# A change to a kernel

A Trainium2 kernel in Tile. Each change is traced through the code before it is run; then its result is given, and at the end why.

## The inputs

From the reference program:

~~~python
kernel_name = 'mk_hybrid_d2_jaxref_r4_2a8d07'
~~~

The reference program's inputs, by name, type and shape:

~~~text
L0_attn_a_x: float32 [2, 2048, 256]
L0_attn_a_W_in: float32 [256, 512]
L0_attn_a_W_xproj: float32 [256, 128]
L0_attn_a_W_dt: float32 [64, 256]
L0_attn_a_b_dt: float32 [256]
L0_attn_a_W_out: float32 [256, 256]
L0_attn_a_b_out: float32 [256]
L0_attn_a_W_res: float32 [256, 32]
L0_attn_a_A_log: float32 [16]
L0_attn_b_attn_W: float32 [256, 512]
L0_attn_b_attn_b: float32 [512]
L0_attn_b_freq_W: float32 [512, 64]
L0_attn_b_freq_b: float32 [64]
L0_attn_b_out_W: float32 [128, 256]
L0_attn_b_out_b: float32 [256]
L0_attn_b_proj_W: float32 [256, 256]
L0_attn_b_proj_b: float32 [256]
L0_attn_b_identity: float32 [256]
L0_ffn_slot_init: float32 [64, 256]
L0_ffn_w1: float32 [512, 128]
L0_ffn_b1: float32 [128]
L0_ffn_w2: float32 [128, 64]
L0_ffn_b2: float32 [64]
L0_ffn_tau: float32 [1]
L0_ffn_Wih: float32 [768, 256]
L0_ffn_Whh: float32 [768, 256]
L0_ffn_bih: float32 [768]
L0_ffn_bhh: float32 [768]
L0_ffn_wq: float32 [256, 64]
L0_ffn_bq: float32 [64]
L0_ffn_wk: float32 [256, 64]
L0_ffn_bk: float32 [64]
L0_ffn_wv: float32 [256, 256]
L0_ffn_bv: float32 [256]
L0_ffn_ln_g: float32 [256]
L0_ffn_ln_b: float32 [256]
L0_ffn_wvp: float32 [256, 256]
L0_ffn_bvp: float32 [256]
L0_ffn_wo: float32 [256, 256]
L0_ffn_bo: float32 [256]
L1_attn_a_W_in: float32 [1024, 256]
L1_attn_a_conv_w: float32 [512, 4]
L1_attn_a_conv_b: float32 [512]
L1_attn_a_k_ssm: float32 [512, 1024]
L1_attn_a_D_skip: float32 [512]
L1_attn_a_W_out: float32 [256, 512]
L1_attn_b_Wq: float32 [256, 256]
L1_attn_b_Wk: float32 [256, 256]
L1_attn_b_Wv: float32 [256, 256]
L1_attn_b_Wo: float32 [256, 256]
L1_ffn_W1: float32 [1024, 256]
L1_ffn_b1: float32 [1024]
L1_ffn_W2: float32 [256, 1024]
L1_ffn_b2: float32 [256]
~~~

## The kernel

This version passes the check below. Parts that the changes do not touch are left out, as marked.

~~~python
import math
from contextlib import ExitStack
import concourse.bass as bass
import concourse.tile as tile
from concourse import mybir
from concourse.bass import ds
from concourse.masks import make_causal_mask, make_identity
from concourse._compat import with_exitstack
F32 = mybir.dt.float32
AF = mybir.ActivationFunctionType
ALU = mybir.AluOpType
AX = mybir.AxisListType
PSUM = bass.MemoryType.PSUM
DRAM = bass.MemoryType.DRAM
P = 128
B, S, D = 2, 2048, 256
NT = B * S
NI = NT // P
NB = S // P
CH = 512
NCH = NT // CH
LN_EPS = 1e-5
N = 16
TS = 16
SUBS = 4
CSCALE = 2.0**30
SMALL = 1e-10
MAG_EPS = 1e-8
LN10 = math.log(10.0)
LOG_EXP = "natural_log_exp_and_others"
MAGIC = 12582912.0
TWO_PI_HI = 6.28125
TWO_PI_LO = 2.0 * math.pi - TWO_PI_HI
PI_BELOW = 3.1415925
L_CONV = 1024
TOEP = L_CONV + P
KREV = 1280
MASKED = -1e30
BF16 = mybir.dt.bfloat16
HALF = P // 2
GROUPS = 32
TG = 16
F32R = mybir.dt.float32r
def new(pool, shape, name, **kw):
    return pool.tile(list(shape), F32, name=name, tag=name, **kw)
class Kernel:
    def __init__(self, tc, ins):
        self.tc, self.nc, self.a = tc, tc.nc, ins
    def constants(self, pool):
        nc = self.nc
        self.ident = new(pool, [P, P], "ident")
        make_identity(nc, self.ident)
        self.ones1 = new(pool, [1, P], "ones1")
        nc.vector.memset(self.ones1, 1.0)
    def load(self, pool, name, shape=None, pat=None, eng=None, **kw):
        ap = self.a[name]
        if pat is not None:
            ap = ap.rearrange(pat, **kw)
        t = new(pool, shape or ap.shape, "w_" + name)
        (eng or self.nc.sync).dma_start(out=t, in_=ap)
        return t
    def load_row(self, pool, name):
        return self.load(pool, name, pat="(o n) -> o n", o=1)
    def load_cols(self, pool, name):
        n = self.a[name].shape[0]
        p = min(n, P)
        t = new(pool, [p, n // p], "w_" + name)
        with self.nc.allow_non_contiguous_dma(reason="a short vector"):
            self.nc.sync.dma_start(out=t, in_=self.a[name].rearrange("(k p) -> p k", p=p))
        return t
    def load_bcast(self, pool, name, parts=P):
        n = self.a[name].shape[0]
        t = new(pool, [parts, n], "w_" + name)
        self.nc.sync.dma_start(
            out=t, in_=self.a[name].rearrange("(o n) -> o n", o=1).to_broadcast([parts, n])
        )
        return t
    def rsqrt(self, pool, out, v, name):
        nc = self.nc
        y = new(pool, v.shape, name + "_y")
        nc.scalar.activation(y, v, AF.Sqrt)
        nc.vector.reciprocal(y, y)
        w = new(pool, v.shape, name + "_w")
        nc.vector.tensor_tensor(w, v, y, ALU.mult)
        nc.vector.tensor_tensor(w, w, y, ALU.mult)
        nc.vector.tensor_scalar(w, w, -0.5, 1.5, ALU.mult, ALU.add)
        nc.vector.tensor_tensor(out, y, w, ALU.mult)
    def norm_transpose(self, pool, psum, src, tiles, xT, xtok=None, lo=None):
        nc = self.nc
        G = min(8, len(tiles))
# ... lines 91 to 120 left out
    def add_to_x(self, i, ps):
        self.nc.vector.tensor_tensor(self.x[:, i, :], self.x[:, i, :], ps, ALU.add)
    def scan_tables(self, zs, dtd, dxd, tabd):
        tc, nc = self.tc, self.nc
        with ExitStack() as c:
            wp = c.enter_context(tc.tile_pool(name="sa_w", bufs=1))
            tp = c.enter_context(tc.tile_pool(name="sa_t", bufs=2))
            lp = c.enter_context(tc.tile_pool(name="sa_ln", bufs=3))
            xp = c.enter_context(tc.tile_pool(name="sa_x", bufs=16))
            pp = c.enter_context(tc.tile_pool(name="sa_ps", bufs=4, space=PSUM))
            pt = c.enter_context(tc.tile_pool(name="sa_pt", bufs=2, space=PSUM))
# ... lines 132 to 136 left out
            hp = c.enter_context(tc.tile_pool(name="sa_h", bufs=2))
            zero = new(wp, [4, TG * 64], "sa_zero")
            nc.vector.memset(zero, 0.0)
            for d in (dtd, dxd):
                nc.sync.dma_start(out=d[:, NT : NT + TG, :].rearrange("r t j -> r (t j)"), in_=zero)
            def src(i):
                t = new(xp, [P, D], "sa_xi")
                nc.sync.dma_start(out=t, in_=self.a["x"][i * P : (i + 1) * P, :])
                return t
# ... lines 146 to 197 left out
        nc.scalar.activation(e, ps, AF.Abs, bias=bias)
        nc.scalar.activation(e, e, AF.Exp, scale=-1.0)
# ... lines 200 to 213 left out
    def scan(self, y, dtd, dxd, tabd):
        tc, nc = self.tc, self.nc
        V, A, G = nc.vector, nc.scalar, nc.gpsimd
        J, TURN = 64, TG * GROUPS
        with ExitStack() as c:
            cp = c.enter_context(tc.tile_pool(name="sc_c", bufs=1))
            wp = c.enter_context(tc.tile_pool(name="sc_w", bufs=2))
            yp = c.enter_context(tc.tile_pool(name="sc_y", bufs=2))
            pp = c.enter_context(tc.tile_pool(name="sc_ps", bufs=1, space=PSUM))
            py = c.enter_context(tc.tile_pool(name="sc_py", bufs=2, space=PSUM))
            pa = c.enter_context(tc.tile_pool(name="sc_pa", bufs=1, space=PSUM))
# ... lines 225 to 304 left out
            def load(t0, j):
                tc_, ng, dx, cs = tg[j]
                for d, t in ((dtd, ng), (dxd, dx)):
                    for b in range(B):
                        ap = d[:, ds(t0 + b * S, TG), :].rearrange("r t j -> r (t j)")
                        nc.sync.dma_start(
                            out=t[b * 64 : (b + 1) * 64].rearrange("p t j -> p (t j)"),
                            in_=ap.unsqueeze(0).to_broadcast([16, 4, TG * J]),
                        )
            def rows(t0, j):
                A.copy(tg[j][0], tabs[:, :, ds(t0, TG)])
            def picked(j, k2):
                V.tensor_tensor(
                    tg[j][3][:, k2], tg[j][0][:, 2 + k2, :].unsqueeze(2).to_broadcast([P, TG, 8]),
                    pick.rearrange("p b r -> p (b r)").unsqueeze(1).to_broadcast([P, TG, 8]), ALU.mult,
                )
            def decay(j, s0, n, what):
                ng = tg[j][1][:, s0 : s0 + n]
                if what == 0:
                    A.activation(ng, ng, AF.Exp, scale=aneg)
                else:
                    A.activation(ng, ng, AF.Identity, scale=0.125, bias=-0.125)
            def drive(j, k, k2, o):
                A.activation(
                    bx[o][:, k2], tg[j][2][:, k], AF.Identity, scale=tg[j][0][:, k2, k : k + 1],
                    bias=0.0 if k2 else SMALL,
                )
# ... lines 332 to 411 left out
            def project(g, k, yps):
                for k2 in range(2):
                    nc.tensor.matmul(
                        yps[:, k, :], hist[g][:, k, k2], tg[g][3][:, k2, k], start=k2 == 0, stop=k2 == 1
                    )
            def outputs(t0, yps):
                ys = new(yp, [J, B, 4, TG], "ys")
                V.tensor_copy(ys, yps.rearrange("p t (b r) -> p b r t", b=B))
                for r in range(4):
                    nc.sync.dma_start(
                        out=yv[(r % 2) * J : (r % 2 + 1) * J, r // 2, :, ds(t0, TG)], in_=ys[:, :, r]
                    )
# ... lines 424 to 439 left out
                        def act_gap(k):
                            for k2 in range(2):
                                if k + 1 < TG:
                                    drive(j, k + 1, k2, (k + 1) % 2)
                                else:
                                    drive(nxt, 0, k2, 0)
                            if k == 1:
                                rows(iv + (g + 1) * TG, nxt)
                            if 3 <= k < 11:
                                decay(nxt, (k - 3) // 2 * 4, 4, (k - 3) % 2)
                        def dve_gap(k):
                            if k == 1 and late is not None:
                                outputs(*late)
                            if k in (3, 4):
                                picked(nxt, k - 3)
                        for k in range(TG):
                            def before():
                                if k:
                                    project(j, k - 1, yps)
                                elif late is not None:
                                    project(1 - j, TG - 1, late[1])
# ... lines 461 to 464 left out
    def sublayer_a(self):
        tc, nc = self.tc, self.nc
        with ExitStack() as c:
            dp = c.enter_context(tc.tile_pool(name="a_dram", bufs=1, space=DRAM))
            kp = c.enter_context(tc.tile_pool(name="a_keep", bufs=1))
            tabd = dp.tile([96, NT], F32, name="tabd", tag="tabd")
            dtd = dp.tile([4, NT + TG, 64], F32, name="dtd", tag="dtd")
            dxd = dp.tile([4, NT + TG, 64], F32, name="dxd", tag="dxd")
# ... lines 473 to 480 left out
            pp = c.enter_context(tc.tile_pool(name="a_ps", bufs=4, space=PSUM))
# ... lines 482 to 489 left out
    def open_x(self):
        self.x = new(self.xpool(), [P, NI, D], "x")
    def load_x(self, src):
        xv = src.rearrange("(i p) d -> p i d", p=P)
        for i in range(0, NI, 4):
            self.nc.sync.dma_start(out=self.x[:, i : i + 4, :], in_=xv[:, i : i + 4, :])
    def router_weights(self, pool):
        tc, nc = self.tc, self.nc
        V, A = nc.vector, nc.scalar
# ... lines 499 to 516 left out
        with tc.tile_pool(name="rw_t", bufs=1) as tp, tc.tile_pool(name="rw_ps", bufs=1, space=PSUM) as pp:
# ... lines 518 to 553 left out
    def router(self):
        tc, nc = self.tc, self.nc
        V, A = nc.vector, nc.scalar
        w = self.r
        with ExitStack() as c:
            kp = c.enter_context(tc.tile_pool(name="r_k", bufs=1))
            lp = c.enter_context(tc.tile_pool(name="r_ln", bufs=3))
            tp = c.enter_context(tc.tile_pool(name="r_t", bufs=2))
            pt = c.enter_context(tc.tile_pool(name="r_pt", bufs=2, space=PSUM))
            pp = c.enter_context(tc.tile_pool(name="r_ps", bufs=3, space=PSUM))
            pa = c.enter_context(tc.tile_pool(name="r_pa", bufs=1, space=PSUM))
# ... lines 565 to 627 left out
    def transposed(self, pool, pt, t, name):
        ps = new(pt, [P, 2, P], "ps_tr")
        for k in range(2):
            self.nc.tensor.transpose(ps[:, k, :], t[:, k * P : (k + 1) * P], self.ident)
        out = new(pool, [P, 2, P], name)
        self.nc.vector.tensor_copy(out, ps)
        return out
    def slots(self, tp, pp, pt, si_ps):
        nc = self.nc
        V, A = nc.vector, nc.scalar
        w = self.r
        slot = w["slot"]
        def product(lhs, rhs, n, bias=None, n0=0):
            ps = new(pp, [P, CH], "ps")
            o = ps[:, :n]
            if bias is not None:
                nc.tensor.matmul(o, self.ones1, bias, start=True, stop=False)
            for k in range(2):
                nc.tensor.matmul(
                    o, lhs[:, k, :], rhs[:, k, n0 : n0 + n], start=bias is None and k == 0, stop=k == 1
                )
            return o
# ... lines 650 to 690 left out
        ps = new(pt, [P, P], "ps_tr")
# ... lines 692 to 702 left out
        ve = new(tp, [P, 1], "s_ve")
# ... lines 704 to 716 left out
    def bias_rows(self, pool, row, name, n):
        nc = self.nc
        V = nc.vector
        t = pool.tile([P, n], BF16, name=name, tag=name)
# ... lines 721 to 723 left out
        for k in range(3):
            piece = pool.tile([1, n], BF16, name=f"{name}_{k}", tag=f"{name}_{k}")
# ... lines 726 to 730 left out
    def sublayer_b(self):
        tc, nc = self.tc, self.nc
        V, A, G = nc.vector, nc.scalar, nc.gpsimd
        TURN, H = 1.0 / (2.0 * math.pi), 64
        with ExitStack() as c:
            kp = c.enter_context(tc.tile_pool(name="b_k", bufs=1))
# ... lines 737 to 740 left out
            ones_b = kp.tile([P, P], BF16, name="b_ones", tag="b_ones")
            V.memset(ones_b, 1.0)
            total = new(kp, [P, 2, H], "b_sum")
            V.tensor_reduce(
                total[:, 0], self.ident.rearrange("p (a j) -> p j a", a=2), AX.X, ALU.add,
            )
            V.tensor_copy(total[:, 1], total[:, 0])
            total = total.rearrange("p a j -> p (a j)")
            fb = new(kp, [P, 1], "b_fb")
            for half in range(2):
                nc.sync.dma_start(
                    out=fb[half * H : (half + 1) * H, :],
                    in_=self.a["B_freq_b"].rearrange("(p o) -> p o", o=1),
# ... lines 754 to 757 left out
            def before_first(k):
                n = 2**k
                G.tensor_copy(ab[k % 2][:H, :, 0:n], front[:H, 1:2].unsqueeze(2).to_broadcast([H, B, n]))
            def put(k, b, t, w, ps, move):
                n = 2**k
                wa = min(w, S - n - t)
                if wa > 0:
                    move(0, ab[k % 2][:H, b, t + n : t + n + wa], ps[:H, :wa])
                move(1, ab[k % 2][H:, b, t : t + w], ps[H:, :w])
            with ExitStack() as c2:
                lp = c2.enter_context(tc.tile_pool(name="b_ln", bufs=3))
                xp = c2.enter_context(tc.tile_pool(name="b_x", bufs=1))
                pt = c2.enter_context(tc.tile_pool(name="b_pt", bufs=2, space=PSUM))
                pp = c2.enter_context(tc.tile_pool(name="b_ps", bufs=4, space=PSUM))
# ... lines 772 to 776 left out
                with nc.allow_non_contiguous_dma(reason="short vectors"):
                    for j, ap in enumerate((self.a["B_attn_b"][0:D], self.a["B_identity"], self.a["B_out_b"])):
                        nc.sync.dma_start(out=cols[:, :, j], in_=ap.rearrange("(k p) -> p k", p=P))
                ft = new(xp, [P, 2, 2, H], "b_ft")
                for half in range(2):
# ... lines 782 to 785 left out
                def product(out, lhsT, rhs):
                    for k in range(2):
                        nc.tensor.matmul(out, lhsT(k), rhs(k), start=k == 0, stop=k == 1)
                def turned(w):
                    t = new(xp, [P, 2, P], "b_wT", bufs=2)
                    ps = new(pt, [P, 2, 2, P], "ps_tr")
                    for k in range(2):
                        nc.tensor.transpose(ps[:, 0, k, :], w[:, k * P : (k + 1) * P], self.ident)
                    A.copy(t, ps[:, 0])
                    return t
                w0 = new(xp, [P, 2, P], "b_w0")
                for src, dst in ((aw[:, 0, 0:D], w0[:, 0]), (aw[:, 1, 0:D], w0[:, 1]), (ow, wz[:, D:])):
                    t = turned(src)
                    ps = new(pp, [P, CH], "ps")
                    product(ps[:, :P], lambda k: t[:, k], ftk)
# ... lines 801 to 814 left out
                for ch in range(NCH):
                    ps = new(pp, [P, CH], "ps")
                    product(ps, lambda k: w0[:, k], lambda k: xT[:, k, ch * CH : (ch + 1) * CH])
                    def move(half, out, in_):
                        rows = slice(half * H, (half + 1) * H)
                        if half:
                            V.tensor_scalar(out, in_, front[rows, 0:1], None, ALU.add)
                        else:
                            A.activation(out, in_, AF.Identity, bias=front[rows, 0:1])
                    put(0, ch // 4, ch % 4 * CH, CH, ps, move)
                for i in range(NI):
                    ps = new(pp, [P, CH], "ps")
                    for k in range(2):
                        nc.tensor.matmul(
                            ps[:, :D], xT[:, k, i * P : (i + 1) * P], aw[:, k, D:], start=k == 0, stop=False
                        )
                    nc.tensor.matmul(ps[:, :D], ones_b, bv, start=False, stop=True)
                    V.tensor_copy(v[:, i, :], ps[:, :D])
            tp = c.enter_context(tc.tile_pool(name="b_t", bufs=3))
            yp = c.enter_context(tc.tile_pool(name="b_y", bufs=12))
            pf = c.enter_context(tc.tile_pool(name="b_pf", bufs=2, space=PSUM))
            pz = c.enter_context(tc.tile_pool(name="b_pz", bufs=4, space=PSUM))
            px = c.enter_context(tc.tile_pool(name="b_px", bufs=2, space=PSUM))
            c.enter_context(tc.manual_schedule(engines={mybir.EngineType.PE}))
            def phases(k, t0, b):
                f = new(pf, [P, CH], "ps_f")
                nc.tensor.matmul(f, total, ab[k % 2][:, b, t0 : t0 + CH], start=True, stop=True)
                return self.sine(tp, f, fb)
            def level(k, t0, b, sc):
                last, out = k == LEVELS - 1, []
                wide = D if last else 3 * P
                for j0 in range(0, 4, 2):
                    mx, zs = new(tp, [P, 2], "b_mx"), []
                    for j in (j0, j0 + 1):
                        z = new(pz, [P, 3 * P], "ps_z")
                        nc.tensor.matmul(
                            z[:, :wide], sc[:, j * P : (j + 1) * P], wz[:, :wide], start=True, stop=False
                        )
                        nc.tensor.matmul(z[:, :wide], ones_b, bz[:, :wide], start=False, stop=True)
                        V.tensor_reduce(
                            mx[:, j - j0 : j - j0 + 1], z[:, 0:D], AX.X, ALU.max, apply_absolute_value=True
                        )
                        zs.append((b * NB + t0 // P + j, z))
                    V.tensor_scalar(mx, mx, 1e-6, None, ALU.add)
                    V.reciprocal(mx, mx)
                    for j, (i, z) in enumerate(zs):
                        if last:
                            y = new(yp, [P, D], "b_y")
                            V.scalar_tensor_tensor(y, z[:, 0:D], mx[:, j : j + 1], v[:, i, :], ALU.mult, ALU.mult)
                        else:
                            y = new(yp, [P, P], "b_abt")
                            A.activation(y, z[:, D:], AF.Copy, scale=mx[:, j : j + 1])
                        out.append(y)
                return out
            def turn_ab(k, t0, b, ys):
                for j0 in range(0, 4, 2):
                    ps = new(px, [P, D], "ps_x")
                    for j in range(2):
                        nc.tensor.transpose(ps[:, j * P : (j + 1) * P], ys[j0 + j], self.ident)
                    put(
                        k + 1, b, t0 + j0 * P, 2 * P, ps,
                        lambda half, out, in_: A.copy(out, in_) if half else V.tensor_copy(out, in_),
                    )
            def turn_y(y):
                ps = new(px, [P, D], "ps_x")
                for k in range(2):
                    nc.tensor.transpose(ps[:, k * P : (k + 1) * P], y[:, k * P : (k + 1) * P], self.ident)
                yT = new(yp, [P, 2, P], "b_yT")
                A.copy(yT.rearrange("p k t -> p (k t)"), ps)
                return yT
            def project(i, yT):
                ps = new(px, [P, D], "ps_x")
                for k in range(2):
                    nc.tensor.matmul(ps, yT[:, k], pw[:, k], start=k == 0, stop=False)
                nc.tensor.matmul(ps, ones_b, pb, start=False, stop=True)
                self.add_to_x(i, ps)
            LEVELS = S.bit_length() - 1
            todo = [(k, t0, b) for k in range(LEVELS) for t0 in range(S - CH, -1, -CH) for b in range(B)]
            ahead = [phases(*todo[0]), phases(*todo[1])]
            done, ready = None, []
            def turns():
                for args in ready:
                    project(*args)
                del ready[:]
                if done is not None:
                    (k, t0, b), ys = done
                    if k < LEVELS - 1:
                        turn_ab(k, t0, b, ys)
                    else:
                        ready.extend((b * NB + t0 // P + j, turn_y(y)) for j, y in enumerate(ys))
            for g, what in enumerate(todo):
                if what[1:] == (S - CH, 0) and what[0] < LEVELS - 1:
                    before_first(what[0] + 1)
                if g + 2 < len(todo):
                    ahead.append(phases(*todo[g + 2]))
                ys = level(*what, ahead[g])
                turns()
# ... lines 912 to 915 left out
    def sine(self, pool, f, bias):
        nc = self.nc
        V, A = nc.vector, nc.scalar
        u = new(pool, [P, CH], "sn_u")
        A.activation(u, f, AF.Identity, bias=bias)
        k = new(pool, [P, CH], "sn_k")
        V.tensor_scalar(k, u, MAGIC, None, ALU.add)
        V.scalar_tensor_tensor(u, k, MAGIC, u, ALU.subtract, ALU.subtract)
        A.activation(u, u, AF.Sin, scale=-2.0 * PI_BELOW)
        return u
    def sublayer_c(self):
        tc, nc = self.tc, self.nc
        V, A, G = nc.vector, nc.scalar, nc.gpsimd
        E, TAPS = 4, L_CONV // P
        Q = P // 4
        W = L_CONV + P + P - Q
        with ExitStack() as c:
            dp = c.enter_context(tc.tile_pool(name="c_dram", bufs=1, space=DRAM))
            yd = dp.tile([E * P, NB, B, P], F32, name="c_yd", tag="c_yd")
            xd = dp.tile([E * P, NT], F32, name="c_xd", tag="c_xd")
            kp = c.enter_context(tc.tile_pool(name="c_k", bufs=1))
# ... lines 937 to 945 left out
            kb = c.enter_context(tc.tile_pool(name="c_kb", bufs=3))
            kr = self.a["C_krev"]
            def kernels(e, g):
                t = new(kb, [P, 4, W], "toep")
                for r in range(2):
                    first = kr.offset + (e * P + 4 * g + 2 * r) * KREV
                    (nc.scalar if r else nc.sync).dma_start(
                        out=t[r * (P - Q) : r * (P - Q) + Q, 2 * r : 2 * r + 2],
                        in_=bass.AP(kr.tensor, first, [[1, Q], [KREV, 2], [1, W]]),
# ... lines 955 to 959 left out
                A.copy(b[0 : 2 * Q, :, 3 * Q : W], b[2 * Q : P, :, Q : W - 2 * Q])
                return t
            with tc.tile_pool(name="c_ln", bufs=2) as lp, tc.tile_pool(name="c_pl", bufs=2, space=PSUM) as pl:
                self.norm_transpose(lp, pl, lambda i: self.x[:, i, :], list(range(NI)), xT)
            tp = c.enter_context(tc.tile_pool(name="c_t", bufs=2))
            xp = c.enter_context(tc.tile_pool(name="c_xin", bufs=3))
            pp = c.enter_context(tc.tile_pool(name="c_ps", bufs=2, space=PSUM))
            pt = c.enter_context(tc.tile_pool(name="c_pt", bufs=1, space=PSUM))
            pc = c.enter_context(tc.tile_pool(name="c_pc", bufs=2, space=PSUM))
            po = c.enter_context(tc.tile_pool(name="c_po", bufs=1, space=PSUM))
            c.enter_context(tc.manual_schedule(engines={mybir.EngineType.PE}))
            last = [None]
            def produce(e, ch):
# ... lines 973 to 977 left out
                if i0 == 0:
                    V.memset(xin[:, 0:3], 0.0)
                else:
                    V.tensor_copy(xin[:, 0:3], last[0][:, CH : CH + 3])
                A.copy(xin[:, 3:], ps)
# ... lines 983 to 989 left out
                G.dma_start(out=xd[e * P : (e + 1) * P, cs], in_=xs)
                return e, ch, xs
            def turn(e, ch, xs):
                b, i0 = ch // 4, ch % 4 * 4
                ps = new(pt, [P, 4, P], "ps_t")
                for j in range(4):
                    nc.tensor.transpose(ps[:, j, :], xs[:, j * P : (j + 1) * P], self.ident)
                V.tensor_copy(
                    xring[e % 2][:, :, TAPS + i0 : TAPS + i0 + 4, b], ps.rearrange("p j c -> p c j")
                )
            def convolve(e, g, t, ps):
                x = xring[e % 2]
                for m in range(TAPS + 1):
                    for j in range(4):
                        lo = L_CONV - m * P + j // 2 * (P - Q)
                        nc.tensor.matmul(
                            ps[j * 32 : (j + 1) * 32, g % 4, :],
                            x[:, 4 * g + j, TAPS - m : TAPS - m + NB, :].rearrange("p i b -> p (i b)"),
                            t[:, j, lo : lo + P], start=m == 0, stop=m == TAPS,
                        )
            def leave(e, g, ps):
                ys = new(tp, [P, 4, P], "c_ys")
                A.copy(ys, ps[:, :, ::-1])
                rows = slice(e * P + 4 * g, e * P + 4 * g + 16)
                A.dma_start(out=yd[rows].rearrange("(s j) i b t -> (j i b) s t", j=4), in_=ys)
            def finish(e, ch):
# ... lines 1016 to 1026 left out
                V.tensor_tensor(yc, yc, sz, ALU.mult)
                return e, ch, yc
            def project(e, ch, yc):
                for j0 in range(0, 4, 2):
                    ps = new(po, [P, 2, D], "ps_o")
                    for j in (j0, j0 + 1):
                        nc.tensor.matmul(
                            ps[:, j - j0], yc[:, j * P : (j + 1) * P], wo[:, e, :], start=True, stop=True
                        )
                    i = ch * 4 + j0
                    V.tensor_tensor(self.x[:, i : i + 2, :], self.x[:, i : i + 2, :], ps, ALU.add)
            due = []
            def later(step, *todo):
                for f, args in due:
                    f(*args)
                due[:] = [(step, a) for a in todo]
            for ch in range(NCH):
                t = produce(0, ch)
# ... lines 1045 to 1067 left out
    def ternary_weights(self, pool):
        tc, nc = self.tc, self.nc
        V = nc.vector
        w = self.f = {}
        w["b1"] = self.load_cols(pool, "G_b1")
        w["ones"] = pool.tile([P, P], BF16, name="t_onesb", tag="t_onesb")
        V.memset(w["ones"], 1.0)
        with tc.tile_pool(name="t_t", bufs=1) as tp, tc.tile_pool(name="t_ps", bufs=1, space=PSUM) as pp:
            ones = new(tp, [P, P], "t_ones")
            V.memset(ones, 1.0)
            for n in ("W1T", "W2T"):
                t3 = self.load(tp, "G_" + n, pat="(k p) n -> p k n", p=P)
                w[n] = pool.tile(list(t3.shape), F32R, name="t_" + n, tag="t_" + n)
                t = t3.rearrange("p k n -> p (k n)")
                sm = new(tp, [P, 1], "t_sm")
                V.tensor_reduce(sm, t, AX.X, ALU.add, apply_absolute_value=True)
                ps = new(pp, [P, 1], "t_tot")
                nc.tensor.matmul(ps, ones, sm, start=True, stop=True)
                g = new(tp, [P, 1], "t_g")
                V.tensor_scalar(g, ps, 1.0 / (P * t.shape[1]), 1e-5, ALU.mult, ALU.add)
                V.reciprocal(g, g)
                V.tensor_scalar(t, t, g, MAGIC, ALU.mult, ALU.add)
                V.tensor_scalar(t, t, MAGIC, 1.0, ALU.subtract, ALU.min)
                V.tensor_scalar(w[n].rearrange("p k n -> p (k n)"), t, -1.0, None, ALU.max)
            w["b2"] = self.bias_rows(pool, self.load_row(tp, "G_b2"), "t_b2", D)
    def feed_forward(self, out=None):
        tc, nc = self.tc, self.nc
        V, A = nc.vector, nc.scalar
        w = self.f
        FF = 8
        r32 = lambda pool, shape, name: pool.tile(list(shape), F32R, name=name, tag=name)
        with ExitStack() as c:
            kp = c.enter_context(tc.tile_pool(name="f_k", bufs=1))
            lp = c.enter_context(tc.tile_pool(name="f_ln", bufs=3))
            tp = c.enter_context(tc.tile_pool(name="f_t", bufs=4))
            hp = c.enter_context(tc.tile_pool(name="f_h", bufs=2))
            pt = c.enter_context(tc.tile_pool(name="f_pt", bufs=2, space=PSUM))
            pp = c.enter_context(tc.tile_pool(name="f_ps", bufs=4, space=PSUM))
            po = c.enter_context(tc.tile_pool(name="f_po", bufs=2, space=PSUM))
            xT = [r32(kp, [P, 2, NT], f"f_xT{s}") for s in range(2)]
            self.norm_transpose(lp, pt, lambda i: self.x[:, i, :], list(range(NI)), xT[0], lo=xT[1])
            for ch in range(NCH):
                hT = [r32(hp, [P, FF, CH], f"f_hT{s}") for s in range(2)]
                for f in range(FF):
                    ps = new(pp, [P, CH], "ps")
# ... lines 1113 to 1121 left out
                for j in range(4):
                    i = ch * 4 + j
                    ps = new(po, [P, D], "ps_o")
                    for f in range(FF):
                        for s in range(2):
                            nc.tensor.matmul(
                                ps, hT[s][:, f, j * P : (j + 1) * P], w["W2T"][:, f, :],
                                start=f + s == 0, stop=False,
                            )
                    nc.tensor.matmul(ps, w["ones"], w["b2"], start=False, stop=True)
                    self.add_to_x(i, ps)
                    if out is not None:
                        nc.sync.dma_start(out=out[i * P : (i + 1) * P, :], in_=self.x[:, i, :])
    def split(self, pool, x, hi, lo, eng=None):
        self.nc.scalar.copy(hi, x)
        (eng or self.nc.vector).tensor_tensor(lo, x, hi.bitcast(F32), ALU.subtract)
    def attention_inputs(self, qd, kd, vd):
        tc, nc = self.tc, self.nc
        V, A, G = nc.vector, nc.scalar, nc.gpsimd
        with ExitStack() as c:
            kp = c.enter_context(tc.tile_pool(name="di_k", bufs=1))
            lp = c.enter_context(tc.tile_pool(name="di_ln", bufs=2))
            hp = c.enter_context(tc.tile_pool(name="di_h", bufs=2))
            tp = c.enter_context(tc.tile_pool(name="di_t", bufs=2))
            pl = c.enter_context(tc.tile_pool(name="di_pl", bufs=2, space=PSUM))
            pq = c.enter_context(tc.tile_pool(name="di_pq", bufs=4, space=PSUM))
            pv = c.enter_context(tc.tile_pool(name="di_pv", bufs=2, space=PSUM))
# ... lines 1149 to 1161 left out
            for name, row in (("D_cos", 1), ("D_sin", 2)):
                t = new(kp, [P, S], "d_" + name)
                ap = self.a[name]
                nc.sync.dma_start(
                    out=t, in_=bass.AP(ap.tensor, ap.offset + row * S, [[0, 16], [2 * S, 8], [1, S]])
                )
                table.append(t)
            cos, sin = table
            for ch in range(NCH):
                b, t0 = ch // 4, (ch % 4) * CH
                xT = new(hp, [P, 2, CH], "d_xT")
                self.norm_transpose(lp, pl, lambda i: self.x[:, i, :], list(range(ch * 4, ch * 4 + 4)), xT)
                cs = slice(t0, t0 + CH)
                for dst, n in ((qd, "WqP"), (kd, "WkP")):
# ... lines 1176 to 1183 left out
                    for m, t in ((0, cos), (1, sin), (0, sin), (1, cos)):
                        pr = new(tp, [P, CH], f"d_rope{len(prods)}")
                        V.tensor_tensor(pr, eo[m], t[:, cs], ALU.mult)
                        prods.append(pr)
                    G.tensor_tensor(r[:, 0], prods[0], prods[1], ALU.subtract)
                    G.tensor_tensor(r[:, 1], prods[2], prods[3], ALU.add)
                    halves = [tp.tile([P, 2, CH], F32R, name=f"d_half{j}", tag=f"d_half{j}") for j in range(2)]
                    self.split(tp, r, halves[0], halves[1], G)
                    for j in range(2):
                        for m in range(2):
                            nc.sync.dma_start(
                                out=dst[b, :, j, m * 8 : (m + 1) * 8, cs], in_=halves[j][:, m, :].bitcast(F32)
                            )
                for j in range(4):
# ... lines 1198 to 1202 left out
                    A.copy(vs, ps)
                    nc.sync.dma_start(out=vd[i * P : (i + 1) * P, :], in_=vs)
    def sublayer_d(self):
        tc, nc = self.tc, self.nc
        V, A, G = nc.vector, nc.scalar, nc.gpsimd
        HR, ROWS = 64, 66
        r32 = lambda pool, shape, name: pool.tile(list(shape), F32R, name=name, tag=name)
        with ExitStack() as c:
            dp = c.enter_context(tc.tile_pool(name="d_dram", bufs=1, space=DRAM))
            qd = dp.tile([B, 16, 2, 16, S], F32, name="d_qd", tag="d_qd")
            kd = dp.tile([B, 16, 2, 16, S], F32, name="d_kd", tag="d_kd")
            vd = dp.tile([NT, D], F32, name="d_vd", tag="d_vd")
            sd = dp.tile([32, 2, 4 * CH], F32, name="d_sd", tag="d_sd")
            kp = c.enter_context(tc.tile_pool(name="d_k", bufs=1))
            maskf = new(kp, [P, P], "d_maskf")
            make_causal_mask(nc, maskf, MASKED)
            mask, identr = r32(kp, [P, P], "d_mask"), r32(kp, [P, P], "d_identr")
            V.tensor_copy(mask, maskf)
            V.tensor_copy(identr, self.ident)
            late_keys = new(kp, [P, CH], "d_late")
            G.memset(late_keys, 0.0)
            G.affine_select(
                out=late_keys, in_=late_keys, compare_op=ALU.is_ge, fill=MASKED, base=CH - P,
                pattern=[[-1, CH]], channel_multiplier=1,
            )
            KR, QR = 6, 3
            kring = [r32(kp, [P, 4, CH], f"d_kt{j}") for j in range(KR)]
            flat = lambda t, lo, hi: t[lo:hi].bitcast(F32).rearrange("p h t -> p (h t)")
            for t in kring:
                G.memset(flat(t, HR, P), 0.0)
                G.memset(flat(t, HR, ROWS), 1.0)
            vring = [new(kp, [P, NB, 4, 32], f"d_ve{j}") for j in range(2)]
            for t in vring:
                G.memset(t, 1.0)
            self.attention_inputs(qd, kd, vd)
            qp = c.enter_context(tc.tile_pool(name="d_q", bufs=1))
            qring = [r32(qp, [P, 4, CH], f"d_qt{j}") for j in range(QR)]
            for t in qring:
                G.memset(flat(t, HR, P), 0.0)
            tp = c.enter_context(tc.tile_pool(name="d_t", bufs=2))
            jp = c.enter_context(tc.tile_pool(name="d_j", bufs=1))
            op = c.enter_context(tc.tile_pool(name="d_o", bufs=3))
            sp = c.enter_context(tc.tile_pool(name="d_s", bufs=6))
            pm = c.enter_context(tc.tile_pool(name="d_pm", bufs=3, space=PSUM))
            pe = c.enter_context(tc.tile_pool(name="d_pe", bufs=3, space=PSUM))
            po = c.enter_context(tc.tile_pool(name="d_po", bufs=1, space=PSUM))
            px = c.enter_context(tc.tile_pool(name="d_px", bufs=1, space=PSUM))
            wo = self.load(kp, "D_WoP", pat="(k p) n -> p k n", p=P)
            def stack(t, src, b, g, blk, order):
                for r, half in enumerate(order):
                    nc.sync.dma_start(
                        out=t[r * 16 : (r + 1) * 16].bitcast(F32),
                        in_=src[b, g * 4 : g * 4 + 4, half, :, blk * CH : (blk + 1) * CH].rearrange("h c t -> c h t"),
                    )
            def load_unit(b, g, ch):
                n = b * 4 + g
                if ch == 0:
                    for hh in range(4):
                        h = g * 4 + hh
                        nc.sync.dma_start(
                            out=vring[n % 2][:, :, hh, 0:16],
                            in_=vd[b * S : (b + 1) * S, h * 16 : (h + 1) * 16].rearrange("(i p) e -> p i e", p=P),
                        )
                stack(kring[(n * 4 + ch) % KR], kd, b, g, ch, (0, 0, 1, 1))
                q = qring[(n * 4 + ch) % QR]
                stack(q, qd, b, g, ch, (0, 1, 0, 1))
                if n * 4 + ch >= QR:
                    G.memset(flat(q, HR, ROWS), 0.0)
                ks = [kring[(n * 4 + j) % KR] for j in range(ch + 1)]
                return b, g, ch, q, ks, vring[n % 2]
            def maxima(unit):
                b, g, ch, q, ks, ve = unit
                part = new(tp, [P, 4, 4, 4], "d_part")
                for hh in range(4):
                    for i in range(4):
                        for j in range(ch + 1):
                            w = (i + 1) * P if j == ch else CH
                            ps = new(pm, [P, CH], "ps_m")
                            nc.tensor.matmul(
                                ps[:, :w], q[:, hh, i * P : (i + 1) * P], ks[j][:, hh, :w], start=True, stop=True
                            )
                            if j == ch:
                                junk = new(jp, [P, CH], "d_junk")
                                V.tensor_tensor_reduce(
                                    out=junk[:, :w], in0=ps[:, :w], in1=late_keys[:, CH - w :], scale=1.0,
                                    scalar=MASKED, op0=ALU.add, op1=ALU.max, accum_out=part[:, hh, i, j : j + 1],
                                )
                            else:
                                V.tensor_reduce(part[:, hh, i, j : j + 1], ps[:, :w], AX.X, ALU.max)
                            yield
                mx = new(tp, [P, 16], "d_mx")
                V.tensor_reduce(
                    mx, part[:, :, :, : ch + 1].rearrange("p h i j -> p (h i) j"), AX.X, ALU.max, negate=True
                )
                ps = new(px, [P, CH], "ps_x")
                nc.tensor.transpose(ps[:16, :P], mx, self.ident)
                hi, lo = r32(tp, [16, P], "d_mhi"), r32(tp, [16, P], "d_mlo")
                A.copy(hi, ps[:16, :P])
                V.tensor_tensor(lo, ps[:16, :P], hi.bitcast(F32), ALU.subtract)
                for r, t in ((HR, hi), (HR + 1, lo)):
                    A.dma_start(out=q[r : r + 1].bitcast(F32).rearrange("o h (i t) -> o h i t", t=P), in_=t.bitcast(F32))
                yield
            def attend(unit, o, filler):
                b, g, ch, q, ks, ve = unit
                nk = 4 * ch + 4
                def values(kt, q0, prs):
                    for hh in range(4):
                        nc.tensor.matmul(
                            o[hh * 32 : (hh + 1) * 32, q0:], ve[:, kt, hh, :], prs[hh][:, q0:],
                            start=kt == 0, stop=kt == nk - 1,
                        )
                before = None
                for kt in range(nk):
                    diag = kt >= 4 * ch
                    q0 = max(0, kt - 4 * ch) * P
                    prs = []
                    for hh in range(4):
                        s = new(pe, [P, CH], "ps_e")
                        nc.tensor.matmul(
                            s[:, q0:], ks[kt // 4][:, hh, kt % 4 * P : (kt % 4 + 1) * P], q[:, hh, q0:],
                            start=True, stop=not diag,
                        )
                        if diag:
                            nc.tensor.matmul(s[:, q0 : q0 + P], mask, identr, start=False, stop=True)
                        pr = new(sp, [P, CH], "d_p")
                        A.activation(pr[:, q0:], s[:, q0:], AF.Exp, scale=0.25)
                        prs.append(pr)
                        filler((kt * 4 + hh + 1) / (4 * nk))
                    if before is not None:
                        values(*before)
                    before = (kt, q0, prs)
                values(*before)
                on, n = new(op, [P, CH], "d_on"), (b * 4 + g) * 4 + ch
                A.copy(on, o)
                G.dma_start(out=sd[n, 0].rearrange("(h t) -> h t", h=4), in_=on[16:P:32])
                rs = new(tp, [P, 16], "d_rs")
                G.dma_start(out=rs, in_=sd[n, 0].rearrange("(p e) -> p e", e=16))
                V.reciprocal(rs, rs)
                G.dma_start(out=sd[n, 1].rearrange("(p e) -> p e", e=16), in_=rs)
                return on
            def normalize(unit, on):
                b, g, ch = unit[:3]
                rc = new(tp, [P, CH], "d_rc")
                ap = sd[(b * 4 + g) * 4 + ch, 1].rearrange("(h t) -> h t", h=4)
                for hh in range(4):
                    G.dma_start(
                        out=rc[hh * 32 : (hh + 1) * 32], in_=ap[hh : hh + 1].to_broadcast([32, CH])
                    )
                G.tensor_tensor(on, on, rc, ALU.mult)
            def project(unit, on):
                b, g, ch = unit[:3]
                for i0 in range(0, 4, 2):
                    ps = new(px, [P, CH], "ps_x")
                    for i in (i0, i0 + 1):
                        nc.tensor.matmul(
                            ps[:, (i - i0) * D : (i - i0 + 1) * D], on[:, i * P : (i + 1) * P], wo[:, g, :],
                            start=True, stop=True,
                        )
                    n = b * NB + ch * 4 + i0
                    V.tensor_tensor(
                        self.x[:, n : n + 2, :], self.x[:, n : n + 2, :],
                        ps.rearrange("p (i d) -> p i d", i=2), ALU.add,
                    )
            keys = [(b, g, ch) for b in range(B) for g in range(4) for ch in range(4)]
            c.enter_context(tc.manual_schedule(engines={mybir.EngineType.PE}))
            units = [load_unit(*keys[0]), load_unit(*keys[1])]
            for _ in maxima(units[0]):
                pass
            late = None
            for n, key in enumerate(keys):
                unit = units[n]
                todo, total, done = None, 0, 0
                if n + 1 < len(keys):
                    todo, total = maxima(units[n + 1]), 16 * (keys[n + 1][2] + 1) + 1
                if n + 2 < len(keys):
                    units.append(load_unit(*keys[n + 2]))
                state = [0]
                def filler(share):
                    ready = total if share >= 0.85 else min(total - 1, math.ceil(total * share / 0.7))
                    while todo is not None and state[0] < ready:
                        next(todo)
                        state[0] += 1
                o = new(po, [P, CH], "ps_o")
                if late is not None:
                    normalize(*late)
                on = attend(unit, o, filler)
                filler(1.0)
                if late is not None:
                    project(*late)
                late = (unit, on)
            normalize(*late)
            project(*late)
@with_exitstack
def kernel_body(ctx: ExitStack, tc: tile.TileContext, ins, out):
    k = Kernel(tc, ins)
    k.constants(ctx.enter_context(tc.tile_pool(name="const", bufs=1)))
    k.xpool = lambda: ctx.enter_context(tc.tile_pool(name="xpool", bufs=1, side="right"))
    k.sublayer_a()
    with tc.tile_pool(name="rw", bufs=1) as rw:
# ... lines 1402 to 1406 left out
    with tc.tile_pool(name="tw", bufs=1) as tw:
# ... lines 1408 to 1411 left out
def layouts(inputs):
# ... lines 1413 to 1415 left out
    A = "L0_attn_a_"
# ... lines 1417 to 1425 left out
    phases = np.linspace(0.0, 2.0 * np.pi * (1.0 - 1.0 / N), N).astype(np.float32)
    h0 = np.float32(0.01) * np.stack([np.cos(phases), np.sin(phases)])
    o["A_h0"] = np.tile(h0.astype(np.float32)[:, None, :], (1, 4, 1)).reshape(128)
    F = "L0_ffn_"
# ... lines 1430 to 1437 left out
    C = "L1_attn_a_"
# ... lines 1439 to 1445 left out
    G = "L1_ffn_"
# ... lines 1447 to 1450 left out
    for n in ("q", "k"):
        w = a[Dn + "W" + n].reshape(16, 16, D)
        for suffix, order in (("P", np.arange(16)), ("S", swap)):
            pad = np.zeros((16, 32, D), w.dtype)
            pad[:, 1:17] = w[:, order]
            o[f"D_W{n}{suffix}"] = pad.reshape(512, D).T
    o["D_WvT"] = a[Dn + "Wv"].T
# ... lines 1458 to 1466 left out
    o["D_cos"], o["D_sin"] = np.tile(tc, (4, 1)), np.tile(ts, (4, 1))
    return {k: np.ascontiguousarray(v) for k, v in o.items()}
def kernel(**inputs):
    import concourse.bacc as _bacc
    from concourse.bass_utils import run_bass_kernel_spmd as _run
    nc = _bacc.Bacc("TRN2", target_bir_lowering=False, num_devices=1)
    arrays, args = {}, {}
    for name, a in layouts(inputs).items():
        arrays[f"in_{name}"] = a
        args[name] = nc.dram_tensor(f"in_{name}", a.shape, mybir.dt.from_np(a.dtype), kind="ExternalInput").ap()
    out = nc.dram_tensor("out_x", [NT, D], F32, kind="ExternalOutput").ap()
    with tile.TileContext(nc) as tc:
        kernel_body(tc, args, out)
    r = _run(nc, [arrays], core_ids=[0])
    return r.results[0]["out_x"].reshape(B, S, D)
~~~

## The check

Each version is built for the chip and then run in the instruction-level simulator with its race detector on. The run must end, and the outputs must be finite and agree with the reference within bounds. A version can fail by a data race, a semaphore race, a deadlock, NaN or inf, wrong values, a read of memory that it has not written, or a refusal by the build. The simulator fills memory that was never written with NaN and refuses most reads of bytes that still belong to an earlier tile. Tile gives a tile its slot at its first write; tiles of one tag take their slots in the order in which the code first writes them, while other ready work may be reordered; a deadlock over slots is found when the kernel is built.

## Change 1, to the kernel above

~~~diff
--- before.py
+++ after.py
@@ -1214,11 +1214,6 @@
             vd = dp.tile([NT, D], F32, name="d_vd", tag="d_vd")
             sd = dp.tile([32, 2, 4 * CH], F32, name="d_sd", tag="d_sd")
             kp = c.enter_context(tc.tile_pool(name="d_k", bufs=1))
-            maskf = new(kp, [P, P], "d_maskf")
-            make_causal_mask(nc, maskf, MASKED)
-            mask, identr = r32(kp, [P, P], "d_mask"), r32(kp, [P, P], "d_identr")
-            V.tensor_copy(mask, maskf)
-            V.tensor_copy(identr, self.ident)
             late_keys = new(kp, [P, CH], "d_late")
             G.memset(late_keys, 0.0)
             G.affine_select(
@@ -1237,23 +1232,25 @@
             self.attention_inputs(qd, kd, vd)
             qp = c.enter_context(tc.tile_pool(name="d_q", bufs=1))
             qring = [r32(qp, [P, 4, CH], f"d_qt{j}") for j in range(QR)]
+            q2ring = [r32(qp, [P, 2, CH], f"d_qq{j}") for j in range(2)]
+            k2ring = [r32(qp, [P, 2, CH], f"d_kk{j}") for j in range(5)]
             for t in qring:
                 G.memset(flat(t, HR, P), 0.0)
             tp = c.enter_context(tc.tile_pool(name="d_t", bufs=2))
             jp = c.enter_context(tc.tile_pool(name="d_j", bufs=1))
             op = c.enter_context(tc.tile_pool(name="d_o", bufs=3))
-            sp = c.enter_context(tc.tile_pool(name="d_s", bufs=6))
-            pm = c.enter_context(tc.tile_pool(name="d_pm", bufs=3, space=PSUM))
+            sp = c.enter_context(tc.tile_pool(name="d_s", bufs=9))
+            pm = c.enter_context(tc.tile_pool(name="d_pm", bufs=4, space=PSUM))
             pe = c.enter_context(tc.tile_pool(name="d_pe", bufs=3, space=PSUM))
             po = c.enter_context(tc.tile_pool(name="d_po", bufs=1, space=PSUM))
-            px = c.enter_context(tc.tile_pool(name="d_px", bufs=1, space=PSUM))
             wo = self.load(kp, "D_WoP", pat="(k p) n -> p k n", p=P)
-            def stack(t, src, b, g, blk, order):
+            def stack(t, t2, src, b, g, blk, order):
                 for r, half in enumerate(order):
                     nc.sync.dma_start(
                         out=t[r * 16 : (r + 1) * 16].bitcast(F32),
                         in_=src[b, g * 4 : g * 4 + 4, half, :, blk * CH : (blk + 1) * CH].rearrange("h c t -> c h t"),
                     )
+                nc.sync.dma_start(out=t2[HR:P].bitcast(F32), in_=t[0:HR, 1::2].bitcast(F32))
             def load_unit(b, g, ch):
                 n = b * 4 + g
                 if ch == 0:
@@ -1263,38 +1260,39 @@
                             out=vring[n % 2][:, :, hh, 0:16],
                             in_=vd[b * S : (b + 1) * S, h * 16 : (h + 1) * 16].rearrange("(i p) e -> p i e", p=P),
                         )
-                stack(kring[(n * 4 + ch) % KR], kd, b, g, ch, (0, 0, 1, 1))
-                q = qring[(n * 4 + ch) % QR]
-                stack(q, qd, b, g, ch, (0, 1, 0, 1))
-                if n * 4 + ch >= QR:
-                    G.memset(flat(q, HR, ROWS), 0.0)
-                ks = [kring[(n * 4 + j) % KR] for j in range(ch + 1)]
-                return b, g, ch, q, ks, vring[n % 2]
+                u = n * 4 + ch
+                stack(kring[u % KR], k2ring[u % 5], kd, b, g, ch, (0, 0, 1, 1))
+                q, q2 = qring[u % QR], q2ring[u % 2]
+                stack(q, q2, qd, b, g, ch, (0, 1, 0, 1))
+                ks, k2s = ([ring[(n * 4 + j) % len(ring)] for j in range(ch + 1)] for ring in (kring, k2ring))
+                return b, g, ch, q, ks, vring[n % 2], q2, k2s
             def maxima(unit):
-                b, g, ch, q, ks, ve = unit
+                b, g, ch, q, ks, ve, q2, k2s = unit
                 part = new(tp, [P, 4, 4, 4], "d_part")
-                for hh in range(4):
+                for hp in range(2):
                     for i in range(4):
                         for j in range(ch + 1):
                             w = (i + 1) * P if j == ch else CH
-                            ps = new(pm, [P, CH], "ps_m")
-                            nc.tensor.matmul(
-                                ps[:, :w], q[:, hh, i * P : (i + 1) * P], ks[j][:, hh, :w], start=True, stop=True
-                            )
-                            if j == ch:
-                                junk = new(jp, [P, CH], "d_junk")
-                                V.tensor_tensor_reduce(
-                                    out=junk[:, :w], in0=ps[:, :w], in1=late_keys[:, CH - w :], scale=1.0,
-                                    scalar=MASKED, op0=ALU.add, op1=ALU.max, accum_out=part[:, hh, i, j : j + 1],
-                                )
-                            else:
-                                V.tensor_reduce(part[:, hh, i, j : j + 1], ps[:, :w], AX.X, ALU.max)
+                            two = [new(pm, [P, CH], "ps_m") for _ in range(2)]
+                            for ps, qs, kt in (
+                                (two[0], q[0:HR, 2 * hp], ks[j][0:HR, 2 * hp]), (two[1], q2[HR:P, hp], k2s[j][HR:P, hp]),
+                            ):
+                                nc.tensor.matmul(ps[:, :w], qs[:, i * P : (i + 1) * P], kt[:, :w], start=True, stop=True)
+                            for hh, ps in enumerate(two, 2 * hp):
+                                if j == ch:
+                                    junk = new(jp, [P, CH], "d_junk")
+                                    V.tensor_tensor_reduce(
+                                        out=junk[:, :w], in0=ps[:, :w], in1=late_keys[:, CH - w :], scale=1.0,
+                                        scalar=MASKED, op0=ALU.add, op1=ALU.max, accum_out=part[:, hh, i, j : j + 1],
+                                    )
+                                else:
+                                    V.tensor_reduce(part[:, hh, i, j : j + 1], ps[:, :w], AX.X, ALU.max)
                             yield
                 mx = new(tp, [P, 16], "d_mx")
                 V.tensor_reduce(
                     mx, part[:, :, :, : ch + 1].rearrange("p h i j -> p (h i) j"), AX.X, ALU.max, negate=True
                 )
-                ps = new(px, [P, CH], "ps_x")
+                ps = new(pm, [P, CH], "ps_m")
                 nc.tensor.transpose(ps[:16, :P], mx, self.ident)
                 hi, lo = r32(tp, [16, P], "d_mhi"), r32(tp, [16, P], "d_mlo")
                 A.copy(hi, ps[:16, :P])
@@ -1303,7 +1301,7 @@
                     A.dma_start(out=q[r : r + 1].bitcast(F32).rearrange("o h (i t) -> o h i t", t=P), in_=t.bitcast(F32))
                 yield
             def attend(unit, o, filler):
-                b, g, ch, q, ks, ve = unit
+                b, g, ch, q, ks, ve = unit[:6]
                 nk = 4 * ch + 4
                 def values(kt, q0, prs):
                     for hh in range(4):
@@ -1320,12 +1318,15 @@
                         s = new(pe, [P, CH], "ps_e")
                         nc.tensor.matmul(
                             s[:, q0:], ks[kt // 4][:, hh, kt % 4 * P : (kt % 4 + 1) * P], q[:, hh, q0:],
-                            start=True, stop=not diag,
+                            start=True, stop=True,
                         )
-                        if diag:
-                            nc.tensor.matmul(s[:, q0 : q0 + P], mask, identr, start=False, stop=True)
                         pr = new(sp, [P, CH], "d_p")
                         A.activation(pr[:, q0:], s[:, q0:], AF.Exp, scale=0.25)
+                        if diag:
+                            G.affine_select(
+                                out=pr[:, q0 : q0 + P], in_=pr[:, q0 : q0 + P], compare_op=ALU.is_ge, fill=0.0,
+                                base=0, pattern=[[1, P]], channel_multiplier=-1,
+                            )
                         prs.append(pr)
                         filler((kt * 4 + hh + 1) / (4 * nk))
                     if before is not None:
@@ -1352,7 +1353,7 @@
             def project(unit, on):
                 b, g, ch = unit[:3]
                 for i0 in range(0, 4, 2):
-                    ps = new(px, [P, CH], "ps_x")
+                    ps = new(pm, [P, CH], "ps_m")
                     for i in (i0, i0 + 1):
                         nc.tensor.matmul(
                             ps[:, (i - i0) * D : (i - i0 + 1) * D], on[:, i * P : (i + 1) * P], wo[:, g, :],
@@ -1373,7 +1374,7 @@
                 unit = units[n]
                 todo, total, done = None, 0, 0
                 if n + 1 < len(keys):
-                    todo, total = maxima(units[n + 1]), 16 * (keys[n + 1][2] + 1) + 1
+                    todo, total = maxima(units[n + 1]), 8 * (keys[n + 1][2] + 1) + 1
                 if n + 2 < len(keys):
                     units.append(load_unit(*keys[n + 2]))
                 state = [0]
~~~

### Trace

**Step 1. The diff in order.**
- H1: `maskf`, `mask`, `identr` and their writers leave pool `d_k`.
- H2: `q2ring` (2) and `k2ring` (5) of `[P, 2, CH]` F32R join `qp`; `sp` goes 6 to 9, `pm` 3 to 4; `px` is dropped; `stack` gains `t2` and an SBUF to SBUF DMA.
- H3: `load_unit` loses the per-unit memset of rows 64 and 65 and returns eight items. `maxima` works on head pairs with 64-row operands, and its transpose takes a `ps_m` tile.
- H4: `attend` unpacks `unit[:6]`.
- H5: the mask matmul goes; `G.affine_select` on `pr` comes after the Exp.
- H6: `project` takes `ps_m`.
- H7: `total` becomes `8 * (ch + 1) + 1`.

**Step 2. Removed names.** `mask` and `identr` had their printed readers in the deleted mask matmul, and `px` in the transpose and `project`, both redirected. `flat` and `ROWS` are still used for the ones rows of `kring`. No printed line of `sublayer_d` names a removed object.

**Step 3. PSUM banks.** Each `[P, CH]` F32 tile is 2048 B, one bank. `pm` 4 + `pe` 3 + `po` 1 = 8, which is the bank count. The `attention_inputs` pools close before these open.

**Step 4. SBUF bytes per partition.**
- Constants: 512 + 512 = 1024. `x`: 32 * 256 * 4 = 32768.
- `d_k`: late 2048, `kring` 6 * 8192 = 49152, `vring` 2 * 8192 = 16384, `wo` 4096; together 71680.
- `d_q`: 24576 + 2 * 4096 + 5 * 4096 = 53248.
- `d_t`: 2 * (256 + 64 + 512 + 512 + 64 + 2048) = 6912. `d_j` 2048, `d_o` 6144, `d_s` 18432.
- Sum: 192256.

The Trainium skill on SBUF gives about 208 KiB usable, about 212,800 B. Could ternary weights be alive too? The lines inside `tw` are left out. Their printed tiles are 8192 + 8192 + 32 + 256 + 512, plus at most 3 * 512 for pieces: 18720. That gives 210976, still about 1,800 below. Hidden tiles in `bias_rows` cannot be counted. The visible sum fits, with a thin margin if that pool is open.

**Step 5. The new DMA.** `out=t2[HR:P]` is `[64, 2, 512]`; `t[0:HR, 1::2]` selects heads 1 and 3, also `[64, 2, 512]`, with a contiguous last dimension and partitions in dim 0. Both sides are bitcast to F32, so nothing is cast on the sync queue. The source rows 0..63 are written by the four preceding DMAs, 16 rows each. Queue order would not make that safe: the Trainium skill on DMA says a dependent DMA must wait on the first one's completion. The accesses are on the tracked tile `t`, so Tile generates that wait.

**Step 6. Are unwritten rows of the new rings read?** Rows 0..63 of `q2` and `k2` have no writer. The readers are `q2[HR:P, hp]` and `k2s[j][HR:P, hp]`, rows 64..127 only, and `attend` unpacks neither ring. The slice bounds close this.

**Step 7. Ring reuse in program order.** At iteration u, `load_unit` for u+2 is issued before `maxima(u+1)` and `attend(u)`.
- `q2ring`: u = 0 writes slot 0 while `maxima(1)` reads slot 1; `maxima(0)` was already issued. u = 29 writes slot 31 % 2 = 1 and `maxima(30)` reads 0.
- `k2ring`: `maxima(u+1)` reaches back to at most u-2. At u = 2, unit 4 goes to slot 4, while `maxima(3)` reads 0, 1, 2, 3. At u = 6, unit 8 goes to slot 3 and `maxima(7)` reads units 4..7, slots 4, 0, 1, 2. At u = 29, unit 31 goes to slot 1 and `maxima(30)` reads units 28..30, slots 3, 4, 0.
- `kring`: unit u+2 replaces u-4, while `attend(u)` reaches only u-3. `qring`: it replaces u-1, whose `attend` was already issued.

Five and two slots suffice.

**Step 8. Does the deleted zeroing of rows 64 and 65 matter?** On `qring` slot 0, unit 3 finds unit 0's negative maxima there. The new maxima read `q[0:HR, 2 * hp]`, rows 0..63, so the stale rows stay out of the sum. Then `A.dma_start` rewrites both rows through `(HR, hi), (HR + 1, lo)` before `attend` reads 128 rows. Rows 66..127 keep the initial zeros. The deletion is harmless.

**Step 9. Pair matmuls.** `qs[:, i * P : (i + 1) * P]` is `[64, 128]`, `kt[:, :w]` is `[64, w]`, and the output is `[128, w]` with w from 128 to 512. The operands of one matmul start together at partition 0, or at 64, start partitions that the TensorE page of the Trainium skill allows. Heads agree: pair hp gives 2hp, and index hp of `1::2` is 2hp + 1, matching `enumerate(two, 2 * hp)`.

Could two row tiles collide in one bank? The PSUM page warns that different row tiles must not write one bank at once. `two` holds two live tiles, hence two banks. The transpose takes one slot and shifts parity, so a bank may later change row tile, but only after VectorE has read the earlier tile and released it. The collision does not occur. The Trainium skill does not name a float32r limit on 64-row tiles.

**Step 10. Slots and PE order.** In `ps_m`, each pair is written and then reduced on VectorE with no later PE instruction needed for its release. The transpose needs `mx`, which depends only on earlier pairs; its readers are the copy to `hi` and the subtraction. `project` fills and frees one tile at a time. For `d_p`, four of the previous kt and four of the current one make 8 of 9 before `values(*before)`. With `ps_e` at 3, an Exp frees a slot without a later PE instruction. No cycle forms.

**Step 11. Filler count.** `maxima` yields 2 * 4 * (ch + 1) times plus once: 9 for ch = 0, 33 for ch = 3. `total` gives the same, so `next` never overruns, and `filler` issues the final row writes once its share reaches 0.85, before the next `attend`.

**Step 12. The new mask.** `s` has keys on partitions and queries on the free axis. The select keeps t - p >= 0, so query at or after key, and writes 0 elsewhere. `late_keys` shows the same convention. `pr` is SBUF, legal for GpSimd, and the touched columns q0..q0+127 were written by the Exp. `values` reads the tracked tile afterwards, from q0 on, in numerator and in the ones columns alike.

Can the unmasked Exp overflow? The maximum covers only keys at or before the query, so a future score may exceed it. Infinity needs a raw gap above about 88 / 0.25 = 352 over 16-element heads. The select discards the value even then, without multiplying it. The input scale is left out, so a small uncertainty remains.

**Step 13. Weighing.** No fault follows from the printed lines. The riskiest new access is the 64-row read of `q2` and `k2` under ring reuse; `u % 5`, `u % 2` and the `HR:P` slices close it. What remains is the unseen part of the SBUF total and the unmasked Exp. The forecast is that the version passes.

Verdict before the run: it passes the check (chance of passing: 78 in 100).

### Result

The version produced NaN or inf.

~~~text
NonfiniteError: dt.float32@ps_e_63755_set:[[512, 128], [1, 512]]_acted has 114 nonfinite elements, 0.1739501953125%
~~~

## Trying a fix

Step 12 names the overflow but wrongly calls it harmless: the check inspects the Exp's result before `G.affine_select`. The message's 114 of 128 * 512 elements are 0.17395 percent. Future scores in the diagonal block need a finite bound before Exp; VectorE supplies it without restoring the mask matmul.

~~~diff
--- before.py
+++ after.py
@@ -1321,4 +1321,6 @@
                             start=True, stop=True,
                         )
+                        if diag:
+                            V.tensor_scalar(s[:, q0 : q0 + P], s[:, q0 : q0 + P], 64.0, None, ALU.min)
                         pr = new(sp, [P, CH], "d_p")
                         A.activation(pr[:, q0:], s[:, q0:], AF.Exp, scale=0.25)
~~~

Allowed scores already have their maximum subtracted, so a bound of 64 leaves them unchanged. Future scores reach at most exp(16), which is finite, and the select still zeroes them. The in-place F32 write adds no tile and needs no later PE work, so the three `ps_e` slots form no new cycle. The remaining risk is a fault that the early stop hid, such as in the 64-row operands or the select; it weighs modestly. Chance of passing: 87 in 100.

The patched version passed the check.

The run confirms that bounding the diagonal block before the Exp removes the nonfinite values and that the outputs agree with the reference; the patched version was not run on a chip. The patch cures the fault and keeps the select and the deleted mask matmul. Each diagonal Exp now waits for a VectorE instruction. No other printed place needs the bound, since `maxima` covers every key of the other blocks.

## Why change 1 failed

The deciding rule is in the check's text, which fails NaN or inf, and the run shows it applied to an intermediate.

Before the change, the mask matmul added `MASKED` to the future keys inside `s`, so their Exp was 0. The maximum could leave those keys out, as `late_keys` makes it do, because the Exp never saw them unmasked.

On a chip the select is meant to replace those elements with 0.0, so the harm may end there; this was not run.

The trace in hindsight. Step 12 went wrong. It found the overflow and dismissed it: "The select discards the value even then, without multiplying it." That concerns the final output only, whereas the check also fails on inf produced on the way. How the select treats inf was also assumed, not shown.

It also leaned on "a raw gap above about 88 / 0.25 = 352 over 16-element heads" as if head size bounded the score; no printed line bounds q and k. Two printed facts together show the risk: `late_keys` removes future keys from the maximum, and nothing in the failing version removes them from `s` before the Exp. The size of the scores is not printed, so an overflow could be expected as possible, not counted.

Step 13 listed the unmasked Exp as a remainder but named the ring reads as the riskiest access. The patched version leaves those reads as they were and passes. The recount of step 4 gives 192256 and 210976 again, and the slot indices of step 7 hold.

To carry over. When a change moves a softmax mask from before the Exp to after it, check whether the subtracted maximum still covers every element the Exp sees. If it excludes the masked ones and nothing else bounds their scores, their Exp can overflow, and a check on intermediates can fail even if a later select discards them.
